# A change to a kernel

A Trainium2 kernel in raw Bass. Each change is traced through the code before it is run; then its result is given, and at the end why.

## The inputs

The reference program's inputs, by name, type and shape:

~~~text
L0_attn_x: float32 [8, 256, 128]
L0_attn_Wq: float32 [128, 1024]
L0_attn_Wk: float32 [128, 1024]
L0_attn_Wv: float32 [128, 1024]
L0_attn_Wo: float32 [1024, 128]
L0_attn_W_feat: float32 [64, 128]
L0_ffn_expert_sel: float32 [32, 128]
L0_ffn_keys: float32 [32, 128, 64]
L0_ffn_values: float32 [32, 64, 128]
L1_attn_ln0_w: float32 [128]
L1_attn_ln0_b: float32 [128]
L1_attn_ln1_w: float32 [4, 128]
L1_attn_ln1_b: float32 [4, 128]
L1_attn_ln2_w: float32 [4, 128]
L1_attn_ln2_b: float32 [4, 128]
L1_attn_time_decay: float32 [4, 128]
L1_attn_time_first: float32 [4, 128]
L1_attn_tmk: float32 [4, 128]
L1_attn_tmv: float32 [4, 128]
L1_attn_tmr: float32 [4, 128]
L1_attn_Wk: float32 [4, 128, 128]
L1_attn_Wv: float32 [4, 128, 128]
L1_attn_Wr: float32 [4, 128, 128]
L1_attn_Wo: float32 [4, 128, 128]
L1_attn_cmk: float32 [4, 128]
L1_attn_cmr: float32 [4, 128]
L1_attn_Wck: float32 [4, 512, 128]
L1_attn_Wcv: float32 [4, 128, 512]
L1_attn_Wcr: float32 [4, 128, 128]
L1_ffn_gate_w: float32 [16, 128]
L1_ffn_w_gate: float32 [16, 128, 64]
L1_ffn_w_up: float32 [16, 128, 64]
L1_ffn_w_down: float32 [16, 64, 128]
L1_ffn_sw_gate: float32 [128, 64]
L1_ffn_sw_up: float32 [128, 64]
L1_ffn_sw_down: float32 [64, 128]
~~~

## The kernel

This version passes the check below. Parts that the changes do not touch are left out, as marked.

~~~python
from contextlib import ExitStack
import concourse.bass as bass
from concourse import mybir
F32 = mybir.dt.float32
BF16 = mybir.dt.bfloat16
ALU = mybir.AluOpType
ACT = mybir.ActivationFunctionType
AX = mybir.AxisListType
P = 128
B, T = 8, 256
N = B * T
G = 512
NG = N // G
NT = G // P
SEQ = G // T
H, HD, NF = 16, 64, 128
NP = H // 2
E0, K0 = 32, 4
C0 = E0 // 2
E1, K1 = 16, 8
C1 = E1 // 2 + 1
L = 4
FC = 4
T1 = T + 1
NVEC = 12
LNW, LNB, MK, MV, MR, DECAY, FIRST, LN2W, LN2B, CMK, CMR = range(11)
LN_EPS = 1e-5
DEN_EPS = 1e-6 * NF
NORM_EPS2 = 1e-24
SIG_MIN = -80.0
FAR = -1e38
TAKEN = 3e38
UNUSED = -3e38
SEMS = [
    "x_in", "wqkv_in", "wfeat_in", "wo_in", "const_in", "sel0_in", "keys_in", "vals_in", "wrwkv_in", "vec_in",
    "rgate_in", "wgu_in", "wdn_in", "shared_in", "esel_in", "sel1_in",
    "ln_centered", "ln_squared", "ln_var", "ln_logged", "ln_rstd", "ln_normed",
    "const_ready", "sel_ready", "ones_ready",
    "ng_ready", "v_done", "v_evac", "proj_done", "stack_odd", "stack_even", "odd_copied", "feat_done", "feat_exp",
    "score_done", "masked", "av_done", "den_ready", "ynormed", "yt_done", "yt_copied", "wo_done", "x1_added",
# ... lines 41 to 54 left out
def two_blocks(nc, ins, out):
    with ExitStack() as ctx:
        def sb(name, shape, dt=F32):
            return ctx.enter_context(nc.sbuf_tensor(name, shape, dt))
        S = {name: ctx.enter_context(nc.semaphore(name)) for name in SEMS}
        bank = [ctx.enter_context(nc.psum_tensor(f"bank{i}", [P, G], F32)) for i in range(8)]
        x = sb("x", [P, N])
        nrm = sb("nrm", [P, N])
        ng = sb("ng", [P, G])
# ... lines 64 to 71 left out
        keys = big[:, 0:E0 * 64]
# ... lines 73 to 76 left out
        wgu = big[:, 4096:4096 + 2 * C1 * P].rearrange("p (s e) -> p s e", s=2)
        wdn = big[:, 4096 + 2 * C1 * P:4096 + 2 * C1 * P + C1 * P].rearrange("p (c d) -> p c d", c=C1)
        sel = sb("sel", [3 * E0, C0 * P], BF16)
# ... lines 80 to 82 left out
        gt = sb("gt", [3 * E0, N], BF16)
# ... lines 84 to 112 left out
        def ones_half(n):
            return minus_half[:, 0:n]
        def dec_col(l):
            return expdec[:, l:l + 1]
        def fixed(eng):
            eng.wait_ge(S["const_in"], 16)
        def Ccol(i):
            return vec[:, L, i:i + 1]
# ... lines 121 to 123 left out
        def _(sp):
            sp.dma_start(x[:, :], dram["x"]).then_inc(S["x_in"], 16)
            sp.dma_start(consts[:, :], dram["consts"]).then_inc(S["const_in"], 16)
            sp.dma_start(wv[:, :], dram["wv"]).then_inc(S["wqkv_in"], 16)
            sp.dma_start(wq[:, :], dram["wq"]).then_inc(S["wqkv_in"], 16)
            sp.dma_start(wk[:, :], dram["wk"]).then_inc(S["wqkv_in"], 16)
            sp.dma_start(wfeat[:, :, :], dram["wfeat"]).then_inc(S["wfeat_in"], 16)
            sp.dma_start(wo[:, :, :], dram["wo"]).then_inc(S["wo_in"], 16)
            sp.dma_start(vec[:, :, :], dram["vec"]).then_inc(S["vec_in"], 16)
            sp.dma_start(esel[:, :], dram["esel"]).then_inc(S["esel_in"], 16)
            sp.dma_start(self32[:, :], dram["sel0"]).then_inc(S["sel0_in"], 16)
            sp.dma_start(keys, dram["keys"]).then_inc(S["keys_in"], 16)
            sp.dma_start(vals, dram["vals"]).then_inc(S["vals_in"], 16)
            sp.dma_start(wrwkv[:, :, :, :], dram["wrwkv"]).then_inc(S["wrwkv_in"], 16)
            sp.dma_start(rgate[:, :], dram["rgate"]).then_inc(S["rgate_in"], 16)
            sp.dma_start(wgu, dram["wgu"]).then_inc(S["wgu_in"], 16)
            sp.dma_start(wdn, dram["wdn"]).then_inc(S["wdn_in"], 16)
            sp.wait_ge(S["sel_ready"], 1)
            sp.dma_start(self32[0:3 * E1, 0:(C1 - 1) * P], dram["sel1"]).then_inc(S["sel1_in"], 16)
            with sp.Fori(0, NG) as g:
                sp.wait_ge(S["y_added"], g + 1)
                sp.dma_start(out[:, bass.ds(g * G, G)], x[:, bass.ds(g * G, G)]).then_inc(S["out_stored"], 16)
            sp.wait_ge(S["out_stored"], 16 * NG)
        rs = sb("rs", [P, N])
        h1 = stack[:, :, :, :].rearrange("p a b c -> p (a b c)")[:, 0:SEQ * T1].rearrange("p (s t) -> p s t", s=SEQ)
        h2 = stack[:, :, :, :].rearrange("p a b c -> p (a b c)")[:, 1024:1024 + SEQ * T1].rearrange("p (s t) -> p s t", s=SEQ)
        fb = feat[:, :, :, :, :].rearrange("p a b c d -> p (a b c) d")
        va = v_aug[:, :, :, :].rearrange("p a b c -> p (a b c)")
# ... lines 152 to 185 left out
        def seqs(ap):
            return ap.rearrange("p (s t) -> p s t", s=SEQ)
        def cur(buf):
            return buf.rearrange("p (s t) -> p s t", s=SEQ)[:, :, 1:T1]
        def prev(buf):
            return buf.rearrange("p (s t) -> p s t", s=SEQ)[:, :, 0:T]
        ITEMS = L * NG
        STEPS = ITEMS + 2
        @block.tensor
        def _(pe):
            def layernorm(first, src, ready):
                for g in range(NG):
                    ready(pe, g)
                    pe.matmul(bank[g][:, :], center, src[:, g * G:(g + 1) * G], start=True,
                              stop=True).then_inc(S["ln_centered"], 1)
                for g in range(NG):
                    pe.wait_ge(S["ln_squared"], first + g + 1)
                    pe.matmul(bank[4 + g][:, :], mean, lnsq[:, g, :], start=True,
                              stop=True).then_inc(S["ln_var"], 1)
            pe.wait_ge(S["const_in"], 16)
            pe.wait_ge(S["x_in"], 16)
            layernorm(0, x, lambda e, g: None)
            pe.wait_ge(S["ln_normed"], NG)
            pe.wait_ge(S["wqkv_in"], 48)
            pe.wait_ge(S["wfeat_in"], 16)
            pe.wait_ge(S["wo_in"], 16)
            PROJ, FEAT, SC, AV, YT, OUT = (0, 1), (2, 3), 4, 5, 6, 7
            with pe.Fori(0, NG) as g:
                pe.wait_ge(S["ng_ready"], g + 1)
                for u in range(2 * NT):
                    if u < 2:
                        pe.wait_ge(S["stack_odd"], 16 * g)
                        pe.wait_ge(S["stack_even"], 16 * g)
                    else:
                        pe.wait_ge(S["v_evac"], 8 * g + u - 1)
                    pe.matmul(bank[PROJ[u % 2]][:, :], ng[:, (u // 2) * P:(u // 2 + 1) * P],
                              wv[:, (u % 2) * G:(u % 2 + 1) * G], start=True, stop=True).then_inc(S["v_done"], 1)
                def proj(p, s):
                    if p == 0:
                        pe.wait_ge(S["v_evac"], 8 * g + 7 + s)
                    else:
                        pe.wait_ge(S["stack_odd"], 16 * g + 2 * (p - 1) + s + 1)
                        pe.wait_ge(S["stack_even"], 16 * g + 2 * (p - 1) + s + 1)
                    w = wq if s == 0 else wk
                    pe.matmul(bank[PROJ[s]][:, :], w[:, p * P:(p + 1) * P], ng[:, :], start=True,
                              stop=True).then_inc(S["proj_done"], 1)
                def features(p, s, h):
                    f = 4 * p + 2 * s + h
                    pe.wait_ge(S["stack_odd"], 16 * g + 2 * p + s + 1)
                    pe.wait_ge(S["stack_even"], 16 * g + 2 * p + s + 1)
                    pe.wait_ge(S["feat_exp"], 32 * g + max(f - 1, 0))
                    pe.matmul(bank[FEAT[f % 2]][:, :], wfeat[:, h, :], stack[:, s, h, :], start=True,
                              stop=True).then_inc(S["feat_done"], 1)
                def score(p, i):
                    b, h = i // 2, i % 2
                    fq, fk = feat[:, p % 2, 0, h, :], feat[:, p % 2, 1, h, :]
                    pe.wait_ge(S["feat_exp"], 32 * g + 4 * p + 4)
                    pe.wait_ge(S["masked"], 32 * g + 4 * p + i)
                    pe.matmul(bank[SC][:, 0:T], fk[:, b * T:b * T + P], fq[:, b * T:(b + 1) * T],
# ... lines 245 to 247 left out
                def attend(p, b):
                    pe.wait_ge(S["masked"], 32 * g + 4 * p + 2 * b + 2)
                    pe.wait_ge(S["ynormed"], 16 * g + 2 * p + b)
                    W = HD + 1
                    for h in range(2):
                        sc = scores[:, 2 * b + h, :]
                        o = bank[AV][:, 2 * h * W:(2 * h + 1) * W]
                        pe.matmul(o, sc[:, 0:P], v_aug[:, 2 * b, 2 * p + h, :], start=True, stop=True)
                        o = bank[AV][:, (2 * h + 1) * W:(2 * h + 2) * W]
                        pe.matmul(o, sc[:, P:2 * P], v_aug[:, 2 * b, 2 * p + h, :], start=True, stop=False)
                        mm = pe.matmul(o, sc[:, 2 * P:3 * P], v_aug[:, 2 * b + 1, 2 * p + h, :],
                                       start=False, stop=True)
                    mm.then_inc(S["av_done"], 1)
# ... lines 261 to 267 left out
                def project_out(p):
# ... lines 269 to 271 left out
                    pe.matmul(bank[OUT][:, :], wo[:, p, :], yt[:, :], start=(p == 0),
                              stop=(p == NP - 1)).then_inc(S["wo_done"], 1)
                pe.wait_ge(S["v_evac"], 8 * g + 8)
                for p in range(NP + 2):
                    a, c, d = p < NP, 1 <= p <= NP, p >= 2
# ... lines 277 to 296 left out
                        features(p, 0, 1)
                        features(p, 1, 0)
                    if c:
                        attend(p - 1, 1)
                    if a:
                        features(p, 1, 1)
            pe.wait_ge(S["x1_added"], NG)
            layernorm(NG, x, lambda e, g: None)
            pe.wait_ge(S["ln_normed"], 2 * NG)
            pe.wait_ge(S["esel_in"], 16)
            def routing(base, cols, E, w):
                with pe.Fori(0, NG) as g:
                    pe.wait_ge(S["rng_ready"], base + g + 1)
                    pe.wait_ge(S["logit_copied"], base + g)
                    if E == E1:
                        pe.wait_ge(S["sq_ready"], g + 1)
                    for t in range(NT):
                        mm = pe.matmul(bank[0][:, t * cols:t * cols + E], ng[:, t * P:(t + 1) * P], w,
                                       start=True, stop=True)
                        if E == E1:
                            mm = pe.matmul(bank[0][:, t * cols + E:t * cols + E + 1], lnsq[:, 0, t * P:(t + 1) * P],
                                           ones[:, 0:1], start=True, stop=True)
                    mm.then_inc(S["logit_done"], 1)
                    fixed(pe)
                    pe.wait_ge(S["parts_ready"], base + g + 1)
                    pe.wait_ge(S["gt_copied"], base + g)
                    for t in range(NT):
                        mm = pe.transpose(bank[1][0:3 * E, :].bitcast(BF16)[:, t * P:(t + 1) * P],
                                          parts[:, t, 0:3 * E], identb[:, :])
                    mm.then_inc(S["gt_done"], 1)
            routing(0, E0, E0, esel[:, :])
            pe.wait_ge(S["gt_copied"], NG)
            pe.wait_ge(S["keys_in"], 16)
            pe.wait_ge(S["vals_in"], 16)
            pe.wait_ge(S["sel_ready"], 1)
            with pe.Fori(0, NG) as g:
                def up(c):
                    pe.wait_ge(S["relu_done"], 16 * g + max(c - 1, 0))
                    pe.matmul(bank[2 + c % 2][:, :], keys[:, c * P:(c + 1) * P], nrm[:, bass.ds(g * G, G)],
                              start=True, stop=True).then_inc(S["up_done"], 1)
                    pe.wait_ge(S["h_done"], 16 * g + max(c - 1, 0))
                    pe.matmul(bank[4 + c % 2][:, :], sel[:, c * P:(c + 1) * P], gt[:, bass.ds(g * G, G)],
                              start=True, stop=True).then_inc(S["gbc_done"], 1)
                def down(c):
                    if c == 0:
                        pe.wait_ge(S["x2_added"], g)
                    pe.wait_ge(S["h_done"], 16 * g + c + 1)
                    pe.matmul(bank[6][:, :], vals[:, c, :], hh[:, c % 3, :], start=(c == 0),
                              stop=(c == C0 - 1)).then_inc(S["down_done"], 1)
                for c in range(C0 + 2):
                    if c < C0:
                        up(c)
                    if c >= 2:
                        down(c - 2)
            pe.wait_ge(S["x2_added"], NG)
            layernorm(2 * NG, x, lambda e, g: None)
            layernorm(3 * NG, nrm, lambda e, g: e.wait_ge(S["ln_normed"], 3 * NG if g == 0 else 3 * NG))
            pe.wait_ge(S["wrwkv_in"], 16)
            pe.wait_ge(S["ln_normed"], 4 * NG)
            CEN1, CEN2, VAR, OV, KCR, RCV = 0, 1, 2, 3, 4, 5
            def enter_a(n):
# ... lines 358 to 366 left out
            def enter_b(n):
                pe.wait_ge(S["squared1"], n + 1)
                if n >= 3:
                    pe.wait_ge(S["logged2"], n - 2)
                pe.matmul(bank[VAR][:, :], mean, sq1, start=True, stop=True).then_inc(S["var1"], 1)
# ... lines 372 to 387 left out
            def leave_o(n):
                pe.wait_ge(S["rw_done"], n + 1)
                pe.wait_ge(S["v_copied"], min(n + 2, ITEMS))
                pe.matmul(bank[OV][:, :], wrwkv[:, n // NG, 3, :], rw, start=True, stop=True).then_inc(S["o_done"], 1)
# ... lines 392 to 398 left out
            def leave_b(n):
                pe.wait_ge(S["squared2"], n + 1)
                pe.wait_ge(S["logged1"], min(n + 3, ITEMS))
                pe.matmul(bank[VAR][:, :], mean, sq2, start=True, stop=True).then_inc(S["var2"], 1)
# ... lines 403 to 435 left out
            pe.wait_ge(S["x3_added"], NG)
            layernorm(4 * NG, x, lambda e, g: None)
            pe.wait_ge(S["ln_normed"], 5 * NG)
            pe.wait_ge(S["gw_sq"], 1)
            pe.matmul(bank[7][:, 0:E1], ones, msk[:, 0, 0:E1], start=True, stop=True).then_inc(S["gw_ss"], 1)
            routing(NG, E1 + 1, E1, rgate[:, :])
            pe.wait_ge(S["gt_copied"], 2 * NG)
            pe.wait_ge(S["wgu_in"], 16)
            pe.wait_ge(S["wdn_in"], 16)
            pe.wait_ge(S["sel_ready"], 2)
            with pe.Fori(0, NG) as g:
                def up1(c):
                    m = P
                    fixed(pe)
                    pe.wait_ge(S["silu_done"], C1 * g + max(c - 1, 0))
                    pe.matmul(bank[0 + c % 2][0:m, :], wgu[:, 0, c * P:c * P + m], nrm[:, bass.ds(g * G, G)],
                              start=True, stop=True).then_inc(S["g_done"], 1)
                    fixed(pe)
                    pe.wait_ge(S["su_done"], C1 * g + max(c - 1, 0))
                    pe.matmul(bank[2 + c % 2][0:m, :], wgu[:, 1, c * P:c * P + m], nrm[:, bass.ds(g * G, G)],
                              start=True, stop=True).then_inc(S["u_done"], 1)
                    if c < C1 - 1:
                        fixed(pe)
                        pe.wait_ge(S["h1_done"], C1 * g + max(c - 1, 0))
                        pe.matmul(bank[4 + c % 2][:, :], sel[0:3 * E1, c * P:(c + 1) * P],
                                  gt[0:3 * E1, bass.ds(g * G, G)], start=True, stop=True).then_inc(S["cbc_done"], 1)
                def down1(c):
                    m = P
                    if c == 0:
                        pe.wait_ge(S["y_added"], g)
                    pe.wait_ge(S["h1_done"], C1 * g + c + 1)
                    pe.matmul(bank[6][:, :], wdn[0:m, c, :], hh[0:m, c % 3, :], start=(c == 0),
                              stop=(c == C1 - 1)).then_inc(S["down1_done"], 1)
                for c in range(C1 + 2):
                    if c < C1:
# ... lines 471 to 474 left out
        def _(act):
            nc.scalar.preload_act_table_set("natural_log_exp_and_others")
            act.wait_ge(S["vec_in"], 16)
            def layernorm(first):
                for g in range(NG):
                    act.wait_ge(S["ln_centered"], first + g + 1)
                    if first:
                        act.wait_ge(S["ln_var"], first)
                    act.activation(lnsq[:, g, :], bank[g][:, :], ACT.Square).then_inc(S["ln_squared"], 1)
                for g in range(NG):
                    act.wait_ge(S["ln_var"], first + g + 1)
                    if first:
                        act.wait_ge(S["ln_normed"], first)
                    act.activation(lnr[:, g, :], bank[4 + g][:, :], ACT.Ln, bias=Ccol(0)).then_inc(S["ln_logged"], 1)
                for g in range(NG):
                    act.wait_ge(S["ln_logged"], first + g + 1)
                    act.activation(lnr[:, g, :], lnr[:, g, :], ACT.Exp, scale=-0.5).then_inc(S["ln_rstd"], 1)
            layernorm(0)
            PROJ, FEAT = (0, 1), (2, 3)
            with act.Fori(0, NG) as g:
                def squares(p, s):
                    act.wait_ge(S["proj_done"], 16 * g + 2 * p + s + 1)
                    act.wait_ge(S["feat_done"], 32 * g + (4 * (p - 1) + 2 * s + 2 if p else 0))
                    act.activation(stack[0:64, s, 0, :], bank[PROJ[s]][0:64, :], ACT.Identity)
                    act.activation(stack[64:128, s, 0, :], bank[PROJ[s]][0:64, :],
                                   ACT.Square).then_inc(S["stack_even"], 1)
                def exps(p):
                    for f in range(4 * p, 4 * p + 4):
                        act.wait_ge(S["feat_done"], 32 * g + f + 1)
                        act.wait_ge(S["score_done"], 32 * g + (4 * (p - 1) if p >= 2 else 0))
                        act.activation(feat[:, p % 2, (f // 2) % 2, f % 2, :], bank[FEAT[f % 2]][:, :],
                                       ACT.Exp).then_inc(S["feat_exp"], 1)
                for p in range(NP):
                    squares(p, 0)
                    squares(p, 1)
                    exps(p)
            layernorm(NG)
            def routing(base, E, src):
                with act.Fori(0, NG) as g:
                    if E == E1:
                        act.wait_ge(S["rng_ready"], base + g + 1)
                        act.wait_ge(S["logit_done"], base + g)
                        act.activation(lnsq[:, 0, :], ng[:, :], ACT.Square).then_inc(S["sq_ready"], 1)
                        act.wait_ge(S["logit_scaled"], 2 * g + 2)
                    else:
                        act.wait_ge(S["logit_bounded"], base + g + 1)
                    act.wait_ge(S["gate_sum"], base + g)
                    act.activation(ex[:, :, 0:E], src[:, :, 0:E], ACT.Exp, scale=-1.0).then_inc(S["gate_exp"], 1)
            routing(0, E0, gn)
            with act.Fori(0, NG) as g:
                for c in range(C0):
                    act.wait_ge(S["up_done"], 16 * g + c + 1)
                    act.wait_ge(S["h_done"], 16 * g + max(c - 1, 0))
                    act.activation(hr[:, c % 2, :], bank[2 + c % 2][:, :], ACT.Relu).then_inc(S["relu_done"], 1)
            layernorm(2 * NG)
            layernorm(3 * NG)
# ... lines 531 to 536 left out
            def enter_sq(n):
                act.wait_ge(S["centered1"], n + 1)
                if n >= 1:
                    act.wait_ge(S["var1"], n)
                act.activation(sq1, bank[0][:, :], ACT.Square).then_inc(S["squared1"], 1)
# ... lines 542 to 591 left out
            def leave_sq(n):
                act.wait_ge(S["centered2"], n + 1)
                if n >= 1:
                    act.wait_ge(S["var2"], n)
                act.activation(sq2, bank[1][:, :], ACT.Square).then_inc(S["squared2"], 1)
# ... lines 597 to 611 left out
            def leave_relu(n):
                act.wait_ge(S["cr_done"], n + 1)
                if n >= 1:
                    act.wait_ge(S["cr_sum"], n)
                act.activation(ecr, bank[4][:, :], ACT.Identity).then_inc(S["cr_copied"], 1)
                for j in range(FC):
                    act.wait_ge(S["ck_done"], 4 * n + j + 1)
                    if n >= 1:
                        act.wait_ge(S["cv_done"], n)
                    act.activation(ckr[:, j, :], bank[6 + j % 2][:, :], ACT.Relu).then_inc(S["ck_relu"], 1)
                act.wait_ge(S["cr_bounded"], n + 1)
                act.activation(ecr, ecr, ACT.Exp, scale=-1.0).then_inc(S["cr_exp"], 1)
# ... lines 624 to 637 left out
                if a:
                    enter_evac(s)
                if c:
                    leave_relu(s - 2)
            layernorm(4 * NG)
            routing(NG, E1, lg)
            with act.Fori(0, NG) as g:
                for c in range(C1):
                    m = P
                    act.wait_ge(S["g_done"], C1 * g + c + 1)
                    act.wait_ge(S["su_done"], C1 * g + max(c - 1, 0))
                    act.activation(hr[0:m, c % 2, :], bank[0 + c % 2][0:m, :], ACT.Silu).then_inc(S["silu_done"], 1)
        @block.gpsimd
        def _(pool):
            pool.wait_ge(S["sel0_in"], 16)
            pool.tensor_copy(sel[:, :], self32[:, :]).then_inc(S["sel_ready"], 1)
            with pool.Fori(0, NG) as g:
                pool.wait_ge(S["ln_normed"], NG)
                pool.wait_ge(S["proj_done"], 16 * g)
                pool.tensor_copy(ng[:, :], nrm[:, bass.ds(g * G, G)]).then_inc(S["ng_ready"], 1)
            def routing(base):
                with pool.Fori(0, NG) as g:
                    pool.wait_ge(S["ln_normed"], 2 * NG if base == 0 else 5 * NG)
                    pool.wait_ge(S["logit_done"], base + g)
                    if base:
                        pool.wait_ge(S["sq_ready"], g)
                    pool.tensor_copy(ng[:, :], nrm[:, bass.ds(g * G, G)]).then_inc(S["rng_ready"], 1)
                    if base:
                        pool.wait_ge(S["ss_guard"], g + 1)
                        pool.wait_ge(S["logit_scaled"], 2 * g)
                        pool.tensor_tensor(gsr[:, :], gsum[:, :], ones_half(NT), ALU.pow).then_inc(S["ss_inv"], 1)
            routing(0)
            pool.wait_ge(S["x2_added"], NG)
            pool.memset(h1[:, :, 0:1], 0.0)
            pool.memset(h2[:, :, 0:1], 0.0)
            for i in range(2):
                pool.memset(kp[i].rearrange("p (s t) -> p s t", s=SEQ)[:, :, 0:1], FAR)
            pool.memset(e3b[:, :], 0.0)
            pool.memset(e4b[:, :], 0.0)
# ... lines 677 to 680 left out
            def enter(n):
                pool.wait_ge(S["affined1"], n + 1)
                if n >= 1:
                    pool.wait_ge(S["mixed1"], 3 * n)
                pool.tensor_tensor(seqs(dif1), h1[:, :, 1:T1], h1[:, :, 0:T], ALU.subtract).then_inc(S["diff1"], 1)
# ... lines 686 to 703 left out
            def leave(n):
                pool.wait_ge(S["affined2"], n + 1)
                if n >= 1:
                    pool.wait_ge(S["mixed2"], 2 * n)
                pool.tensor_tensor(seqs(dif2), h2[:, :, 1:T1], h2[:, :, 0:T], ALU.subtract).then_inc(S["diff2"], 1)
            def bound_r(n):
                pool.wait_ge(S["r_copied"], n + 1)
                pool.tensor_scalar(er[n % 2], er[n % 2], SIG_MIN, None, ALU.max).then_inc(S["r_bounded"], 1)
            def squares(n):
                pool.wait_ge(S["cr_copied"], n + 1)
                pool.tensor_scalar(ecr, ecr, SIG_MIN, None, ALU.max).then_inc(S["cr_bounded"], 1)
                for j in range(FC):
                    pool.wait_ge(S["ck_relu"], 4 * n + j + 1)
                    pool.tensor_tensor(ckr[:, j, :], ckr[:, j, :], ckr[:, j, :], ALU.mult).then_inc(S["ck_squared"], 1)
# ... lines 718 to 731 left out
            pool.wait_ge(S["x3_added"], NG)
            pool.tensor_copy(sel[0:3 * E1, 0:(C1 - 1) * P], self32[0:3 * E1, 0:(C1 - 1) * P]).then_inc(S["sel_ready"], 1)
            pool.wait_ge(S["gw_guard"], 1)
            pool.tensor_tensor(gn[:, 3, 0:E1], gn[:, 2, 0:E1], ones_half(E1), ALU.pow).then_inc(S["gw_inv"], 1)
            routing(NG)
        @block.vector
        def _(dve):
            def layernorm(first, g_src=None):
                for g in range(NG):
                    dve.wait_ge(S["ln_rstd"], first + g + 1)
                    dve.tensor_tensor(nrm[:, g * G:(g + 1) * G], bank[g][:, :], lnr[:, g, :],
                                      ALU.mult).then_inc(S["ln_normed"], 1)
# ... lines 744 to 746 left out
            dve.memset(lg[:, :, :], UNUSED)
            dve.memset(top2[:, :, :], UNUSED)
            dve.memset(v_aug[:, :, :, HD:HD + 1], 1.0).then_inc(S["const_ready"], 1)
            dve.wait_ge(S["const_ready"], 1)
            layernorm(0)
            PROJ, SC, AV, YT, OUT = (0, 1), 4, 5, 6, 7
            with dve.Fori(0, NG) as g:
                dve.wait_ge(S["av_done"], 16 * g)
                for u in range(2 * NT):
                    dve.wait_ge(S["v_done"], 8 * g + u + 1)
                    hv = H // 2
                    dve.tensor_copy(v_aug[:, u // 2, (u % 2) * hv:(u % 2 + 1) * hv, 0:HD],
                                    bank[PROJ[u % 2]][:, :].rearrange("p (h e) -> p h e", h=hv)
                                    ).then_inc(S["v_evac"], 1)
                def copies(p, s):
                    dve.wait_ge(S["proj_done"], 16 * g + 2 * p + s + 1)
                    dve.wait_ge(S["feat_done"], 32 * g + (4 * (p - 1) + 2 * s + 2 if p else 0))
                    y = stack[64:128, s, 1, :]
                    dve.tensor_copy(y, bank[PROJ[s]][64:128, :]).then_inc(S["odd_copied"], 1)
                    dve.wait_ge(S["odd_copied"], 16 * g + 2 * p + s + 1)
                    dve.tensor_tensor(stack[0:64, s, 1, :], y, y, ALU.mult).then_inc(S["stack_odd"], 1)
                def mask(p, i):
                    dve.wait_ge(S["score_done"], 32 * g + 4 * p + i + 1)
                    dve.wait_ge(S["av_done"], 16 * g + (2 * (p - 1) + i // 2 + 1 if p else 0))
                    dve.tensor_tensor(scores[:, i, :], bank[SC][:, 0:3 * P], causal, ALU.mult).then_inc(S["masked"], 1)
                def normalise(p, b):
                    n = 2 * p + b
                    av = bank[AV][:, 0:4 * (HD + 1)].rearrange("p (h j e) -> p h j e", h=2, j=2)
                    dve.wait_ge(S["av_done"], 16 * g + n + 1)
                    dve.tensor_scalar(den[:, b, :], av[:, :, :, HD], DEN_EPS, None, ALU.add).then_inc(S["den_ready"], 1)
                    dve.wait_ge(S["den_ready"], 32 * g + 2 * n + 1)
                    dve.reciprocal(rden[:, b, :], den[:, b, :]).then_inc(S["den_ready"], 1)
                    dve.wait_ge(S["den_ready"], 32 * g + 2 * n + 2)
                    dve.wait_ge(S["yt_done"], 8 * g + p)
                    for h in range(2):
                        ins_ = dve.tensor_tensor(ynorm[:, 2 * b:2 * b + 2, h, :], av[:, h, :, 0:HD],
                                                 rden[:, b, 2 * h:2 * h + 2].unsqueeze(2).to_broadcast([P, 2, HD]),
                                                 ALU.mult)
                    ins_.then_inc(S["ynormed"], 1)
                def copy_yt(p):
                    dve.wait_ge(S["yt_done"], 8 * g + p + 1)
                    dve.wait_ge(S["wo_done"], 8 * g + p)
                    dve.tensor_copy(yt[:, :], bank[YT][:, :]).then_inc(S["yt_copied"], 1)
                for p in range(NP + 2):
                    a, c, d = p < NP, 1 <= p <= NP, p >= 2
# ... lines 792 to 801 left out
                    if c:
                        mask(p - 1, 2)
                        normalise(p - 1, 0)
                        mask(p - 1, 3)
                        normalise(p - 1, 1)
                dve.wait_ge(S["wo_done"], 8 * g + 8)
                xg = x[:, bass.ds(g * G, G)]
                dve.tensor_tensor(xg, bank[OUT][:, :], xg, ALU.add).then_inc(S["x1_added"], 1)
            layernorm(NG)
            def routing(base, E, K):
                with dve.Fori(0, NG) as g:
                    n = base + g + 1
                    dve.wait_ge(S["logit_done"], n)
                    dve.wait_ge(S["gate_exp"], base + g)
                    if E == E0:
                        dve.tensor_copy(lg[:, :, 0:E], bank[0][:, 0:NT * E].rearrange("p (t e) -> p t e", t=NT)
                                        ).then_inc(S["logit_copied"], 1)
                        dve.wait_ge(S["logit_copied"], n)
                        dve.tensor_scalar(gn[:, :, 0:E], lg[:, :, 0:E], SIG_MIN, None,
                                          ALU.max).then_inc(S["logit_bounded"], 1)
                    else:
                        raw = bank[0][:, 0:NT * (E + 1)].rearrange("p (t e) -> p t e", t=NT)
                        dve.tensor_scalar(gsum[:, :], raw[:, :, E], NORM_EPS2, None, ALU.max).then_inc(S["ss_guard"], 1)
                        dve.wait_ge(S["ss_inv"], g + 1)
                        dve.tensor_tensor(lg[:, :, 0:E], raw[:, :, 0:E],
                                          gsr[:, :].unsqueeze(2).to_broadcast([P, NT, E]),
                                          ALU.mult).then_inc(S["logit_scaled"], 1)
                        dve.wait_ge(S["logit_scaled"], 2 * g + 1)
                        dve.tensor_tensor(lg[:, :, 0:E], lg[:, :, 0:E],
                                          gn[:, 3, 0:E].unsqueeze(1).to_broadcast([P, NT, E]),
                                          ALU.mult).then_inc(S["logit_scaled"], 1)
                        dve.wait_ge(S["logit_scaled"], 2 * g + 2)
                        dve.sem_inc(S["logit_copied"], 1)
                        fixed(dve)
                        dve.wait_ge(S["logit_copied"], n)
                    for t in range(NT):
                        last = dve.max(top[:, t, :], lg[:, t, 0:E])
                    last.then_inc(S["top_found"], 1)
                    if K < 8:
                        dve.wait_ge(S["top_found"], n)
                        dve.tensor_copy(top2[:, :, 0:K], top[:, :, 0:K]).then_inc(S["top_packed"], 1)
                        fixed(dve)
# ... lines 844 to 854 left out
                    dve.tensor_scalar(msk[:, :, 0:E], repl[:, :, 0:E], TAKEN, None,
                                      ALU.is_equal).then_inc(S["gate_mask"], 1)
                    dve.wait_ge(S["gate_exp"], n)
                    dve.tensor_scalar(gs[:, :, 0:E], ex[:, :, 0:E], 1.0, None, ALU.add).then_inc(S["gate_sum"], 1)
                    dve.wait_ge(S["gate_sum"], n)
                    dve.reciprocal(gr[:, :, 0:E], gs[:, :, 0:E]).then_inc(S["gate_recip"], 1)
                    dve.wait_ge(S["gate_recip"], n)
                    dve.wait_ge(S["gate_mask"], n)
                    dve.tensor_tensor(gm[:, :, 0:E], gr[:, :, 0:E], msk[:, :, 0:E], ALU.mult).then_inc(S["gate_masked"], 1)
                    dve.wait_ge(S["gate_masked"], n)
                    gates = gm
                    if E == E1:
                        dve.tensor_reduce(gsum[:, :], gm[:, :, 0:E], AX.X, ALU.add).then_inc(S["gate_norm"], 1)
                        dve.wait_ge(S["gate_norm"], 3 * g + 1)
                        dve.reciprocal(den[:, 0, :], gsum[:, :]).then_inc(S["gate_norm"], 1)
                        dve.wait_ge(S["gate_norm"], 3 * g + 2)
                        dve.tensor_tensor(gr[:, :, 0:E], gm[:, :, 0:E],
                                          den[:, 0, :].unsqueeze(2).to_broadcast([P, NT, E]),
                                          ALU.mult).then_inc(S["gate_norm"], 1)
                        dve.wait_ge(S["gate_norm"], 3 * g + 3)
                        gates = gr
                    dve.wait_ge(S["gt_done"], base + g)
                    hi, mid, lo = (parts[:, :, i * E:(i + 1) * E] for i in range(3))
                    dve.tensor_copy(hi, gates[:, :, 0:E]).then_inc(S["part_hi"], 1)
                    dve.wait_ge(S["part_hi"], n)
                    dve.tensor_tensor(r1[:, :, 0:E], gates[:, :, 0:E], hi, ALU.subtract).then_inc(S["part_r1"], 1)
                    dve.wait_ge(S["part_r1"], n)
                    dve.tensor_copy(mid, r1[:, :, 0:E]).then_inc(S["part_mid"], 1)
                    dve.wait_ge(S["part_mid"], n)
                    dve.tensor_tensor(lo, r1[:, :, 0:E], mid, ALU.subtract).then_inc(S["parts_ready"], 1)
                    dve.wait_ge(S["gt_done"], n)
                    dve.tensor_copy(gt[0:3 * E, bass.ds(g * G, G)],
                                    bank[1][0:3 * E, :].bitcast(BF16)[:, 0:G]).then_inc(S["gt_copied"], 1)
            routing(0, E0, K0)
            with dve.Fori(0, NG) as g:
                for c in range(C0):
                    dve.wait_ge(S["relu_done"], 16 * g + c + 1)
                    dve.wait_ge(S["gbc_done"], 16 * g + c + 1)
                    dve.wait_ge(S["down_done"], 16 * g + max(c - 2, 0))
                    dve.tensor_tensor(hh[:, c % 3, :], bank[4 + c % 2][:, :], hr[:, c % 2, :],
                                      ALU.mult).then_inc(S["h_done"], 1)
                dve.wait_ge(S["down_done"], 16 * g + C0)
                xg = x[:, bass.ds(g * G, G)]
                dve.tensor_tensor(xg, bank[6][:, :], xg, ALU.add).then_inc(S["x2_added"], 1)
            layernorm(2 * NG)
            for g in range(NG):
                dve.wait_ge(S["ln_rstd"], 3 * NG + g + 1)
                dve.tensor_tensor(nrm[:, g * G:(g + 1) * G], bank[g][:, :], lnr[:, g, :],
                                  ALU.mult).then_inc(S["ln_normed"], 1)
# ... lines 904 to 907 left out
            def enter_norm(n):
                dve.wait_ge(S["rstd1"], n + 1)
                if n >= 1:
                    dve.wait_ge(S["affined1"], n)
                dve.tensor_tensor(hn1, bank[0][:, :], rs1, ALU.mult).then_inc(S["normed1"], 1)
# ... lines 913 to 990 left out
            def leave_norm(n):
                dve.wait_ge(S["rstd2"], n + 1)
                if n >= 1:
                    dve.wait_ge(S["affined2"], n)
                dve.tensor_tensor(hn2, bank[1][:, :], rs2, ALU.mult).then_inc(S["normed2"], 1)
# ... lines 996 to 1035 left out
            for g in range(NG):
                dve.wait_ge(S["x_out"], ITEMS - NG + g + 1)
                xg = x[:, g * G:(g + 1) * G]
                dve.tensor_tensor(xg, xg, rs[:, g * G:(g + 1) * G], ALU.add).then_inc(S["x3_added"], 1)
            layernorm(4 * NG)
            dve.wait_ge(S["rgate_in"], 16)
            dve.tensor_tensor(msk[:, 0, 0:E1], rgate[:, :], rgate[:, :], ALU.mult).then_inc(S["gw_sq"], 1)
            dve.wait_ge(S["gw_ss"], 1)
            dve.tensor_scalar(gn[:, 2, 0:E1], bank[7][:, 0:E1], NORM_EPS2, None, ALU.max).then_inc(S["gw_guard"], 1)
            dve.wait_ge(S["gw_inv"], 1)
            routing(NG, E1, K1)
            with dve.Fori(0, NG) as g:
                for c in range(C1):
                    m = P
                    n = C1 * g + c
                    dve.wait_ge(S["silu_done"], n + 1)
                    dve.wait_ge(S["u_done"], n + 1)
                    if c < C1 - 1:
                        dve.wait_ge(S["h1_done"], C1 * g + c)
                        dve.tensor_tensor(yt[:, :], bank[2 + c % 2][:, :], hr[:, c % 2, :], ALU.mult).then_inc(S["su_done"], 1)
                        dve.wait_ge(S["su_done"], n + 1)
                        dve.wait_ge(S["cbc_done"], (C1 - 1) * g + c + 1)
                        dve.wait_ge(S["down1_done"], C1 * g + max(c - 2, 0))
                        dve.tensor_tensor(hh[:, c % 3, :], bank[4 + c % 2][:, :], yt[:, :], ALU.mult).then_inc(S["h1_done"], 1)
                    else:
                        dve.wait_ge(S["down1_done"], C1 * g + c - 2)
                        dve.tensor_tensor(hh[0:m, c % 3, :], bank[2 + c % 2][0:m, :], hr[0:m, c % 2, :],
                                          ALU.mult).then_inc(S["su_done"], 1)
                        dve.wait_ge(S["su_done"], n + 1)
                        dve.sem_inc(S["h1_done"], 1)
                dve.wait_ge(S["down1_done"], C1 * g + C1)
                xg = x[:, bass.ds(g * G, G)]
                dve.tensor_tensor(xg, bank[6][:, :], xg, ALU.add).then_inc(S["y_added"], 1)
def arrays_for(inputs):
    import numpy as np
    f = lambda a: np.ascontiguousarray(a)
    i = {k: np.asarray(v) for k, v in inputs.items()}
    c = lambda k: i["L1_attn_" + k]
    eye = np.eye(P, dtype=np.float32)
    tri = np.triu(np.ones((P, P), np.float32))
    one = np.ones((P, P), np.float32)
    consts = np.concatenate([eye - one / P, one / P, eye, one, tri, one, tri], axis=1)
    def selector(E, chunks):
        s = np.zeros((3 * E, chunks * P), np.float32)
        for part in range(3):
            for e in range(E):
                s[part * E + e, e * 64:(e + 1) * 64] = 1.0
        return s
    wf = i["L0_attn_W_feat"]
    half = np.full((HD, NF), -0.5, np.float32)
    wfeat = np.stack([np.concatenate([wf, half]), np.concatenate([half, wf])], axis=1)
    lay = []
    for l in range(L):
        ws = [c("Wk")[l].T, c("Wv")[l].T, c("Wr")[l].T, c("Wo")[l].T]
        ws += [c("Wck")[l][j * P:(j + 1) * P].T for j in range(FC)]
        ws += [c("Wcr")[l].T]
        ws += [c("Wcv")[l][:, j * P:(j + 1) * P].T for j in range(FC)]
        lay.append(np.stack(ws, axis=1))
    wrwkv = np.stack(lay, axis=1)
    vec = np.zeros((P, L + 1, NVEC), np.float32)
    for l in range(L):
        for j, k in enumerate(("ln1_w", "ln1_b", "tmk", "tmv", "tmr", "time_decay", "time_first",
                               "ln2_w", "ln2_b", "cmk", "cmr")):
            vec[:, l, j] = c(k)[l]
    vec[:, L, 0] = LN_EPS
    vec[:, L, 1] = c("ln0_w")
    vec[:, L, 2] = c("ln0_b")
    m = lambda k: i["L1_ffn_" + k]
    ed = lambda a: a.transpose(1, 0, 2).reshape(P, E1 * 64)
    pad = np.zeros((P, 64), np.float32)
    wgu = np.stack([np.concatenate([ed(m("w_gate")), m("sw_gate"), pad], axis=1),
                    np.concatenate([ed(m("w_up")), m("sw_up"), pad], axis=1)], axis=1)
    wdn = np.zeros((P, C1, P), np.float32)
    wdn[:, :C1 - 1] = m("w_down").reshape(C1 - 1, P, P).transpose(1, 0, 2)
    wdn[:64, C1 - 1] = m("sw_down")
    return {k: f(v) for k, v in {
        "x": i["L0_attn_x"].transpose(2, 0, 1).reshape(P, N),
        "consts": consts,
        "wq": i["L0_attn_Wq"], "wk": i["L0_attn_Wk"], "wv": i["L0_attn_Wv"],
        "wfeat": wfeat,
        "wo": i["L0_attn_Wo"].reshape(NP, P, P).transpose(1, 0, 2),
        "vec": vec,
        "esel": i["L0_ffn_expert_sel"].T,
        "sel0": selector(E0, C0),
        "keys": i["L0_ffn_keys"].transpose(1, 0, 2).reshape(P, E0 * 64),
        "vals": i["L0_ffn_values"].reshape(C0, P, P).transpose(1, 0, 2),
        "wrwkv": wrwkv,
        "rgate": m("gate_w").T,
        "wgu": wgu, "wdn": wdn,
        "sel1": selector(E1, C1 - 1),
    }.items()}
def kernel(**inputs):
# ... lines 1128 to 1134 left out
    for name, a in laid.items():
        arrays[f"in_{name}_dram"] = a
        args[name] = nc.dram_tensor(f"in_{name}_dram", a.shape, _mybir.dt.from_np(a.dtype), kind="ExternalInput").ap()
    out = nc.dram_tensor("out_dram", (P, N), F32, kind="ExternalOutput").ap()
# ... lines 1139 to 1143 left out
~~~

## The check

Each version is built for the chip and then run in the instruction-level simulator with its race detector on. The run must end, and the outputs must be finite and agree with the reference within bounds. A version can fail by a data race, a semaphore race, a deadlock, NaN or inf, wrong values, a read of memory that it has not written, or a refusal by the build. The simulator fills memory that was never written with NaN and refuses most reads of bytes that still belong to an earlier tile. The race detector takes semaphore waits and drains, with what follows from them, as order. Queue order serves between TensorE's matmuls and transposes, except in the row-tile case below; on another engine it does not order a compute instruction's write after an earlier compute instruction's read, whatever the distance. It also counts as data races, when nothing orders them, two engines on one PSUM bank and 32-partition quadrant, reads included; two matmuls from different row tiles of one tiling mode into one bank and quadrant; and two Pool instructions in which different Q7 cores both read or both write the same 16 partitions, the cores being counted from each operand's start partition. A wait on an engine's compute instruction covers its earlier compute instructions. Most reads of SBUF or PSUM bytes last written under another tensor's name are refused, padding included.

## Change 1, to the kernel above

~~~diff
--- before.py
+++ after.py
@@ -31,6 +31,21 @@
 FAR = -1e38
 TAKEN = 3e38
 UNUSED = -3e38
+PER_GROUP = [
+    (2 * NT, ["v_done", "v_evac"]),
+    (NP, ["yt_done", "yt_copied", "wo_done"]),
+    (16, ["proj_done", "stack_odd", "stack_even", "odd_copied", "av_done", "ynormed",
+         "up_done", "gbc_done", "relu_done", "h_done", "down_done"]),
+    (32, ["feat_done", "feat_exp", "score_done", "masked", "den_ready"]),
+    (C1, ["g_done", "u_done", "silu_done", "su_done", "h1_done", "down1_done"]),
+    (C1 - 1, ["cbc_done"]),
+    (3, ["gate_norm"]),
+    (2, ["logit_scaled"]),
+    (1, ["ng_ready", "x1_added", "x2_added", "y_added", "rng_ready", "logit_done", "logit_copied", "logit_bounded",
+        "top_found", "top_packed", "top_replaced", "gate_exp", "gate_sum", "gate_recip", "gate_mask",
+        "gate_masked", "part_hi", "part_r1", "part_mid", "parts_ready", "gt_done", "gt_copied", "sq_ready",
+        "ss_guard", "ss_inv"]),
+]
 SEMS = [
     "x_in", "wqkv_in", "wfeat_in", "wo_in", "const_in", "sel0_in", "keys_in", "vals_in", "wrwkv_in", "vec_in",
     "rgate_in", "wgu_in", "wdn_in", "shared_in", "esel_in", "sel1_in",
@@ -140,9 +155,9 @@
             sp.dma_start(wdn, dram["wdn"]).then_inc(S["wdn_in"], 16)
             sp.wait_ge(S["sel_ready"], 1)
             sp.dma_start(self32[0:3 * E1, 0:(C1 - 1) * P], dram["sel1"]).then_inc(S["sel1_in"], 16)
-            with sp.Fori(0, NG) as g:
+            with sp.Fori(1, NG + 1) as g:
                 sp.wait_ge(S["y_added"], g + 1)
-                sp.dma_start(out[:, bass.ds(g * G, G)], x[:, bass.ds(g * G, G)]).then_inc(S["out_stored"], 16)
+                sp.dma_start(out[:, bass.ds((g - 1) * G, G)], x[:, bass.ds((g - 1) * G, G)]).then_inc(S["out_stored"], 16)
             sp.wait_ge(S["out_stored"], 16 * NG)
         rs = sb("rs", [P, N])
         h1 = stack[:, :, :, :].rearrange("p a b c -> p (a b c)")[:, 0:SEQ * T1].rearrange("p (s t) -> p s t", s=SEQ)
@@ -210,7 +225,7 @@
             pe.wait_ge(S["wfeat_in"], 16)
             pe.wait_ge(S["wo_in"], 16)
             PROJ, FEAT, SC, AV, YT, OUT = (0, 1), (2, 3), 4, 5, 6, 7
-            with pe.Fori(0, NG) as g:
+            with pe.Fori(1, NG + 1) as g:
                 pe.wait_ge(S["ng_ready"], g + 1)
                 for u in range(2 * NT):
                     if u < 2:
@@ -300,12 +315,12 @@
                         attend(p - 1, 1)
                     if a:
                         features(p, 1, 1)
-            pe.wait_ge(S["x1_added"], NG)
+            pe.wait_ge(S["x1_added"], NG + 1)
             layernorm(NG, x, lambda e, g: None)
             pe.wait_ge(S["ln_normed"], 2 * NG)
             pe.wait_ge(S["esel_in"], 16)
             def routing(base, cols, E, w):
-                with pe.Fori(0, NG) as g:
+                with pe.Fori(1, NG + 1) as g:
                     pe.wait_ge(S["rng_ready"], base + g + 1)
                     pe.wait_ge(S["logit_copied"], base + g)
                     if E == E1:
@@ -325,17 +340,17 @@
                                           parts[:, t, 0:3 * E], identb[:, :])
                     mm.then_inc(S["gt_done"], 1)
             routing(0, E0, E0, esel[:, :])
-            pe.wait_ge(S["gt_copied"], NG)
+            pe.wait_ge(S["gt_copied"], NG + 1)
             pe.wait_ge(S["keys_in"], 16)
             pe.wait_ge(S["vals_in"], 16)
             pe.wait_ge(S["sel_ready"], 1)
-            with pe.Fori(0, NG) as g:
+            with pe.Fori(1, NG + 1) as g:
                 def up(c):
                     pe.wait_ge(S["relu_done"], 16 * g + max(c - 1, 0))
-                    pe.matmul(bank[2 + c % 2][:, :], keys[:, c * P:(c + 1) * P], nrm[:, bass.ds(g * G, G)],
+                    pe.matmul(bank[2 + c % 2][:, :], keys[:, c * P:(c + 1) * P], nrm[:, bass.ds((g - 1) * G, G)],
                               start=True, stop=True).then_inc(S["up_done"], 1)
                     pe.wait_ge(S["h_done"], 16 * g + max(c - 1, 0))
-                    pe.matmul(bank[4 + c % 2][:, :], sel[:, c * P:(c + 1) * P], gt[:, bass.ds(g * G, G)],
+                    pe.matmul(bank[4 + c % 2][:, :], sel[:, c * P:(c + 1) * P], gt[:, bass.ds((g - 1) * G, G)],
                               start=True, stop=True).then_inc(S["gbc_done"], 1)
                 def down(c):
                     if c == 0:
@@ -348,7 +363,7 @@
                         up(c)
                     if c >= 2:
                         down(c - 2)
-            pe.wait_ge(S["x2_added"], NG)
+            pe.wait_ge(S["x2_added"], NG + 1)
             layernorm(2 * NG, x, lambda e, g: None)
             layernorm(3 * NG, nrm, lambda e, g: e.wait_ge(S["ln_normed"], 3 * NG if g == 0 else 3 * NG))
             pe.wait_ge(S["wrwkv_in"], 16)
@@ -439,26 +454,26 @@
             pe.wait_ge(S["gw_sq"], 1)
             pe.matmul(bank[7][:, 0:E1], ones, msk[:, 0, 0:E1], start=True, stop=True).then_inc(S["gw_ss"], 1)
             routing(NG, E1 + 1, E1, rgate[:, :])
-            pe.wait_ge(S["gt_copied"], 2 * NG)
+            pe.wait_ge(S["gt_copied"], 2 * NG + 1)
             pe.wait_ge(S["wgu_in"], 16)
             pe.wait_ge(S["wdn_in"], 16)
             pe.wait_ge(S["sel_ready"], 2)
-            with pe.Fori(0, NG) as g:
+            with pe.Fori(1, NG + 1) as g:
                 def up1(c):
                     m = P
                     fixed(pe)
                     pe.wait_ge(S["silu_done"], C1 * g + max(c - 1, 0))
-                    pe.matmul(bank[0 + c % 2][0:m, :], wgu[:, 0, c * P:c * P + m], nrm[:, bass.ds(g * G, G)],
+                    pe.matmul(bank[0 + c % 2][0:m, :], wgu[:, 0, c * P:c * P + m], nrm[:, bass.ds((g - 1) * G, G)],
                               start=True, stop=True).then_inc(S["g_done"], 1)
                     fixed(pe)
                     pe.wait_ge(S["su_done"], C1 * g + max(c - 1, 0))
-                    pe.matmul(bank[2 + c % 2][0:m, :], wgu[:, 1, c * P:c * P + m], nrm[:, bass.ds(g * G, G)],
+                    pe.matmul(bank[2 + c % 2][0:m, :], wgu[:, 1, c * P:c * P + m], nrm[:, bass.ds((g - 1) * G, G)],
                               start=True, stop=True).then_inc(S["u_done"], 1)
                     if c < C1 - 1:
                         fixed(pe)
                         pe.wait_ge(S["h1_done"], C1 * g + max(c - 1, 0))
                         pe.matmul(bank[4 + c % 2][:, :], sel[0:3 * E1, c * P:(c + 1) * P],
-                                  gt[0:3 * E1, bass.ds(g * G, G)], start=True, stop=True).then_inc(S["cbc_done"], 1)
+                                  gt[0:3 * E1, bass.ds((g - 1) * G, G)], start=True, stop=True).then_inc(S["cbc_done"], 1)
                 def down1(c):
                     m = P
                     if c == 0:
@@ -491,7 +506,7 @@
                     act.activation(lnr[:, g, :], lnr[:, g, :], ACT.Exp, scale=-0.5).then_inc(S["ln_rstd"], 1)
             layernorm(0)
             PROJ, FEAT = (0, 1), (2, 3)
-            with act.Fori(0, NG) as g:
+            with act.Fori(1, NG + 1) as g:
                 def squares(p, s):
                     act.wait_ge(S["proj_done"], 16 * g + 2 * p + s + 1)
                     act.wait_ge(S["feat_done"], 32 * g + (4 * (p - 1) + 2 * s + 2 if p else 0))
@@ -510,7 +525,7 @@
                     exps(p)
             layernorm(NG)
             def routing(base, E, src):
-                with act.Fori(0, NG) as g:
+                with act.Fori(1, NG + 1) as g:
                     if E == E1:
                         act.wait_ge(S["rng_ready"], base + g + 1)
                         act.wait_ge(S["logit_done"], base + g)
@@ -521,7 +536,7 @@
                     act.wait_ge(S["gate_sum"], base + g)
                     act.activation(ex[:, :, 0:E], src[:, :, 0:E], ACT.Exp, scale=-1.0).then_inc(S["gate_exp"], 1)
             routing(0, E0, gn)
-            with act.Fori(0, NG) as g:
+            with act.Fori(1, NG + 1) as g:
                 for c in range(C0):
                     act.wait_ge(S["up_done"], 16 * g + c + 1)
                     act.wait_ge(S["h_done"], 16 * g + max(c - 1, 0))
@@ -641,7 +656,7 @@
                     leave_relu(s - 2)
             layernorm(4 * NG)
             routing(NG, E1, lg)
-            with act.Fori(0, NG) as g:
+            with act.Fori(1, NG + 1) as g:
                 for c in range(C1):
                     m = P
                     act.wait_ge(S["g_done"], C1 * g + c + 1)
@@ -649,25 +664,28 @@
                     act.activation(hr[0:m, c % 2, :], bank[0 + c % 2][0:m, :], ACT.Silu).then_inc(S["silu_done"], 1)
         @block.gpsimd
         def _(pool):
+            for count, names in PER_GROUP:
+                for name in names:
+                    pool.sem_inc(S[name], count)
             pool.wait_ge(S["sel0_in"], 16)
             pool.tensor_copy(sel[:, :], self32[:, :]).then_inc(S["sel_ready"], 1)
-            with pool.Fori(0, NG) as g:
+            with pool.Fori(1, NG + 1) as g:
                 pool.wait_ge(S["ln_normed"], NG)
                 pool.wait_ge(S["proj_done"], 16 * g)
-                pool.tensor_copy(ng[:, :], nrm[:, bass.ds(g * G, G)]).then_inc(S["ng_ready"], 1)
+                pool.tensor_copy(ng[:, :], nrm[:, bass.ds((g - 1) * G, G)]).then_inc(S["ng_ready"], 1)
             def routing(base):
-                with pool.Fori(0, NG) as g:
+                with pool.Fori(1, NG + 1) as g:
                     pool.wait_ge(S["ln_normed"], 2 * NG if base == 0 else 5 * NG)
                     pool.wait_ge(S["logit_done"], base + g)
                     if base:
                         pool.wait_ge(S["sq_ready"], g)
-                    pool.tensor_copy(ng[:, :], nrm[:, bass.ds(g * G, G)]).then_inc(S["rng_ready"], 1)
+                    pool.tensor_copy(ng[:, :], nrm[:, bass.ds((g - 1) * G, G)]).then_inc(S["rng_ready"], 1)
                     if base:
                         pool.wait_ge(S["ss_guard"], g + 1)
                         pool.wait_ge(S["logit_scaled"], 2 * g)
                         pool.tensor_tensor(gsr[:, :], gsum[:, :], ones_half(NT), ALU.pow).then_inc(S["ss_inv"], 1)
             routing(0)
-            pool.wait_ge(S["x2_added"], NG)
+            pool.wait_ge(S["x2_added"], NG + 1)
             pool.memset(h1[:, :, 0:1], 0.0)
             pool.memset(h2[:, :, 0:1], 0.0)
             for i in range(2):
@@ -750,7 +768,7 @@
             dve.wait_ge(S["const_ready"], 1)
             layernorm(0)
             PROJ, SC, AV, YT, OUT = (0, 1), 4, 5, 6, 7
-            with dve.Fori(0, NG) as g:
+            with dve.Fori(1, NG + 1) as g:
                 dve.wait_ge(S["av_done"], 16 * g)
                 for u in range(2 * NT):
                     dve.wait_ge(S["v_done"], 8 * g + u + 1)
@@ -805,11 +823,11 @@
                         mask(p - 1, 3)
                         normalise(p - 1, 1)
                 dve.wait_ge(S["wo_done"], 8 * g + 8)
-                xg = x[:, bass.ds(g * G, G)]
+                xg = x[:, bass.ds((g - 1) * G, G)]
                 dve.tensor_tensor(xg, bank[OUT][:, :], xg, ALU.add).then_inc(S["x1_added"], 1)
             layernorm(NG)
             def routing(base, E, K):
-                with dve.Fori(0, NG) as g:
+                with dve.Fori(1, NG + 1) as g:
                     n = base + g + 1
                     dve.wait_ge(S["logit_done"], n)
                     dve.wait_ge(S["gate_exp"], base + g)
@@ -883,10 +901,10 @@
                     dve.wait_ge(S["part_mid"], n)
                     dve.tensor_tensor(lo, r1[:, :, 0:E], mid, ALU.subtract).then_inc(S["parts_ready"], 1)
                     dve.wait_ge(S["gt_done"], n)
-                    dve.tensor_copy(gt[0:3 * E, bass.ds(g * G, G)],
+                    dve.tensor_copy(gt[0:3 * E, bass.ds((g - 1) * G, G)],
                                     bank[1][0:3 * E, :].bitcast(BF16)[:, 0:G]).then_inc(S["gt_copied"], 1)
             routing(0, E0, K0)
-            with dve.Fori(0, NG) as g:
+            with dve.Fori(1, NG + 1) as g:
                 for c in range(C0):
                     dve.wait_ge(S["relu_done"], 16 * g + c + 1)
                     dve.wait_ge(S["gbc_done"], 16 * g + c + 1)
@@ -894,7 +912,7 @@
                     dve.tensor_tensor(hh[:, c % 3, :], bank[4 + c % 2][:, :], hr[:, c % 2, :],
                                       ALU.mult).then_inc(S["h_done"], 1)
                 dve.wait_ge(S["down_done"], 16 * g + C0)
-                xg = x[:, bass.ds(g * G, G)]
+                xg = x[:, bass.ds((g - 1) * G, G)]
                 dve.tensor_tensor(xg, bank[6][:, :], xg, ALU.add).then_inc(S["x2_added"], 1)
             layernorm(2 * NG)
             for g in range(NG):
@@ -1044,7 +1062,7 @@
             dve.tensor_scalar(gn[:, 2, 0:E1], bank[7][:, 0:E1], NORM_EPS2, None, ALU.max).then_inc(S["gw_guard"], 1)
             dve.wait_ge(S["gw_inv"], 1)
             routing(NG, E1, K1)
-            with dve.Fori(0, NG) as g:
+            with dve.Fori(1, NG + 1) as g:
                 for c in range(C1):
                     m = P
                     n = C1 * g + c
@@ -1064,7 +1082,7 @@
                         dve.wait_ge(S["su_done"], n + 1)
                         dve.sem_inc(S["h1_done"], 1)
                 dve.wait_ge(S["down1_done"], C1 * g + C1)
-                xg = x[:, bass.ds(g * G, G)]
+                xg = x[:, bass.ds((g - 1) * G, G)]
                 dve.tensor_tensor(xg, bank[6][:, :], xg, ALU.add).then_inc(S["y_added"], 1)
 def arrays_for(inputs):
     import numpy as np
~~~

### Trace

1. The diff, in order.
- `PER_GROUP`: counts 8, 8 (`NP`), 16, 32, 9 (`C1`), 8 (`C1 - 1`), 3, 2, 1 with semaphore names.
- SP: the store loop runs 1..4, with its slices of `out` and `x` at `(g - 1) * G`.
- PE: attention, routing, FFN and final FFN loops run 1..4; the slices of `nrm` and `gt` move. Waits after loops become `x1_added` 5, `gt_copied` 5, `x2_added` 5, `gt_copied` 9.
- ACT: four loops are renumbered, with no slices.
- Pool: a `sem_inc` for every listed name comes first; the loops over `nrm` and `ng` are renumbered; the `x2_added` wait becomes 5.
- DVE: attention, routing, FFN and final FFN loops are renumbered; the slices of `x` and `gt` move.

2. Slices. Is every byte range unchanged? For g = 1, 2, 4, `bass.ds((g - 1) * G, G)` starts at 0, 512 and 1536, with the last end at 2048 = N. The old loop had 0, 512 and 1536 for g = 0, 1, 3. No printed loop keeps a slice at `g * G` over a register g. The slices that stay at `g * G` are in Python loops, among them `layernorm`, the x3 addition and the reads of `rs`. Those start at 0 as before. In bounds, same bytes. The new operands have the old shapes, dtypes and memories, so engine legality does not move.

3. Attention counts. Semaphores per group: `v_done`/`v_evac` 2*NT = 8; `proj_done` 2 per p over 8 p = 16; features 4 per p = 32; masks 32; `av_done` and `ynormed` 2 per p = 16; `den_ready` two per normalise, 16 normalises = 32; `yt_done`, `yt_copied` and `wo_done` 8; `stack_*` and `odd_copied` 16. The table matches. At g = 1, PE waits `ng_ready` >= 2, being 1 from `sem_inc` plus 1 from the copy. Its first matmul waits `stack_odd` >= 16, met by the preset alone. DVE waits `v_done` >= 9 for u = 0, met by preset 8 plus PE's first. At u = 2 PE waits `v_evac` >= 9: preset 8 plus the evacuation of u = 0, which frees bank 0. At g = 4, u = 7 DVE waits 40 = 8 + 32. The final `x1_added` is 1 + 4 = 5, and PE waits for 5.

4. Group seam. Pool at g = 2 waits `proj_done` >= 32, which is preset 16 plus all 16 of the first group, before it overwrites `ng`. The v matmuls of that group come earlier on PE, and a wait on PE's later instruction covers them. DVE at g = 2 waits `av_done` >= 32 before rewriting `v_aug`. Same strength as the old 16.

5. First routing, base 0. `n = base + g + 1` runs 2..5. `logit_done` starts at 1, so 2..5. `gate_exp` is waited at `base + g` = 1 on the first trip, by preset, and 4 at the last. PE waits `logit_copied` >= 1 first, then 2. ACT waits `logit_bounded` >= 2 and `gate_sum` >= 1. `gt_done` >= 1 before `parts` is written, then `gt_done` >= 2 after the transposes. All end at 5. PE waits `gt_copied` >= 5 before reading `gt`.

6. Second routing, base 4. Is the preset counted twice? It is added once in the whole kernel, and base stays NG. The first trip asks n = 6: the state after routing one is 5, plus one = 6. The last n is 9 = 1 + 8, and PE asks `gt_copied` >= 9. Pool asks `logit_done` >= 5, the whole of routing one. The semaphores numbered only by g start fresh: `sq_ready` 1 then 2, asked `g + 1` = 2; `ss_guard` and `ss_inv` the same. `logit_scaled` preset 2: DVE asks 3 after the first product and 4 after the second, ACT asks 4, and Pool asks 2 on the first trip and 4 on the second. `gate_norm` preset 3: asks 4, 5, 6; on the last trip 13, 14, 15 = 3 + 12. `logit_copied` also takes DVE's `sem_inc`, one per group. Part of routing (lines 844 to 854) is left out; the table does name `top_packed` and `top_replaced`.

7. FFNs. First: 16 per group, the last `down_done` ask is 80 = 16 + 64, and `x2_added` is 5 at the end, as both PE and Pool now ask. PE's `down(0)` asks `x2_added` >= g: 1 first by preset, 2 after the first addition. Second: `C1` = 9. `silu_done`, `su_done`, `h1_done`, `down1_done`, `g_done` and `u_done` gain 9 per group, and `n = C1 * g + c` gives 9 first, ask n + 1 = 10 = 9 + 1; the last is 45 = 9 + 36. `cbc_done` gains 8: ask 9 first, 40 last. `y_added`: SP asks 2..5, final count 5. At g = 4, c = 8, `down1_done` is asked at 42, preset 9 + 27 + 6. Correct buffer reuse of `hh[:, c % 3, :]`.

8. Names missing from the table or listed wrongly? `x3_added`, `ln_*`, `sel_ready`, `gw_*` and `out_stored` are counted outside register loops or against constants, and are absent from it. `out_stored` is incremented 16 four times and asked 64. `den` serves both phases, but `den_ready` is incremented only in attention. Every semaphore that a printed register loop compares with g is present.

9. Does a preset race with an ordinary increment? The presets precede Pool's first `tensor_copy` of `nrm`, whose `ng_ready` increment PE needs to pass 2. So all presets are ordered before PE's first group increment. ACT's first group increment follows `proj_done` >= 17, which needs a PE increment; DVE's follows `v_done` >= 9. Later phases inherit this. DVE's early `av_done` >= 16 could only be met by Pool: PE's first increment of it needs DVE's work. SP's `y_added` >= 2 needs DVE's first addition, since the preset is 1.

10. Is the tally at a sequencer increment a false completion signal? The Trainium skill's PSUM page warns that an increment on a sequencer-only instruction does not show that earlier engine work finished. Here the presets stand for no work: they come before Pool's first compute instruction, and each wait that they alone meet was a wait for 0 before. The warning does not bite.

11. Deadlock. Pool issues the presets with no wait before them. Then `sel0_in` and `ln_normed` >= 4 come from SP and DVE; neither needs a preset for `layernorm(0)`. No new cycle.

12. Left out: part of `score`, `project_out`, the RWKV helpers and lines 904 to 907 and 531 to 536, where an absolute wait on a preset semaphore would be one group's count short. The printed lines show none. Builder: `8 * g + u - 1` already subtracts on a register expression, so `(g - 1) * G` uses the same operations, though the Trainium skill does not say how many registers it costs.

13. Weighing. No fault follows from the printed lines. The riskiest access is the first group's use of preset semaphores by DVE and PE, closed by `ng_ready` >= 2 behind all of Pool's `sem_inc` and by `v_done` >= 9 for DVE. The forecast is a pass, with residual risk in left-out waits and builder handling of the expression.

Verdict before the run: it passes the check (chance of passing: 86 in 100).

### Result

The version passed the check.

## Why change 1 passed

A near version deadlocked:

~~~text
DeadlockException: Deadlock detected!
simulate(): machine quiescent with 10 timeline(s) still parked — deadlock:
  Core 0: PE waits for DVE, DVE waits for PE.
  The program has branches, so an instruction said to be still to come may never run.
  Core 0: PE is stuck at I-131 (Matmult, kernel.py:235): v_evac (Sem127) is 0 and must be >= 9. DVE I-4253 (TensorCopy, kernel.py:775) would add 1, but DVE is stuck at it; 7 more instructions would add to it.
  Core 0: DVE is stuck at I-4253 (TensorCopy, kernel.py:775): v_done (Sem126) is 2 and must be >= 9. PE I-122 (Matmult, kernel.py:235) adds 1 on each pass of its loop, and PE is stuck in that loop at I-131; 7 more instructions would add to it.
[cut]
~~~

From that version to this one:

~~~diff
--- before.py
+++ after.py
@@ -32,18 +32,19 @@
 TAKEN = 3e38
 UNUSED = -3e38
-PER_GROUP = {
-    8: ["v_done", "v_evac", "yt_done", "yt_copied", "wo_done"],
-    16: ["proj_done", "stack_odd", "stack_even", "odd_copied", "av_done", "ynormed",
-         "up_done", "gbc_done", "relu_done", "h_done", "down_done"],
-    32: ["feat_done", "feat_exp", "score_done", "masked", "den_ready"],
-    C1: ["g_done", "u_done", "silu_done", "su_done", "h1_done", "down1_done"],
-    C1 - 1: ["cbc_done"],
-    3: ["gate_norm"],
-    2: ["logit_scaled"],
-    1: ["ng_ready", "x1_added", "x2_added", "y_added", "rng_ready", "logit_done", "logit_copied", "logit_bounded",
+PER_GROUP = [
+    (2 * NT, ["v_done", "v_evac"]),
+    (NP, ["yt_done", "yt_copied", "wo_done"]),
+    (16, ["proj_done", "stack_odd", "stack_even", "odd_copied", "av_done", "ynormed",
+         "up_done", "gbc_done", "relu_done", "h_done", "down_done"]),
+    (32, ["feat_done", "feat_exp", "score_done", "masked", "den_ready"]),
+    (C1, ["g_done", "u_done", "silu_done", "su_done", "h1_done", "down1_done"]),
+    (C1 - 1, ["cbc_done"]),
+    (3, ["gate_norm"]),
+    (2, ["logit_scaled"]),
+    (1, ["ng_ready", "x1_added", "x2_added", "y_added", "rng_ready", "logit_done", "logit_copied", "logit_bounded",
         "top_found", "top_packed", "top_replaced", "gate_exp", "gate_sum", "gate_recip", "gate_mask",
         "gate_masked", "part_hi", "part_r1", "part_mid", "parts_ready", "gt_done", "gt_copied", "sq_ready",
-        "ss_guard", "ss_inv"],
-}
+        "ss_guard", "ss_inv"]),
+]
 SEMS = [
     "x_in", "wqkv_in", "wfeat_in", "wo_in", "const_in", "sel0_in", "keys_in", "vals_in", "wrwkv_in", "vec_in",
@@ -664,5 +665,5 @@
         @block.gpsimd
         def _(pool):
-            for count, names in PER_GROUP.items():
+            for count, names in PER_GROUP:
                 for name in names:
                     pool.sem_inc(S[name], count)
~~~

The table is where this renumbering could most easily break, because three of its counts are equal: `2 * NT` = 8, `NP` = 8 and `C1 - 1` = 8, with `C1 = E1 // 2 + 1` = 9. `PER_GROUP` is now a list of pairs and `for count, names in PER_GROUP:` visits every entry, so equal counts do not meet. `v_done` and `v_evac` start at 8 before Pool's first copy.

The near version used a dict. Its literal `8:` and its `C1 - 1:` are the same key, and Python keeps the later value. The names under `8:` were replaced by `["cbc_done"]`, so `v_done`, `v_evac`, `yt_done`, `yt_copied` and `wo_done` got no preset.

The message fits. The 16-count presets were intact, so `stack_odd` and `stack_even` let PE issue u = 0 and 1, and `v_done` is 2. At u = 2 PE needs `v_evac` >= 8 + 2 - 1 = 9, and it is 0. DVE's first evacuation needs `v_done` >= 8 + 0 + 1 = 9. Each engine waits for the other. With the presets, one matmul brings `v_done` to 9 and the first evacuation brings `v_evac` to 9.

The deciding rule is Python's for duplicate dict keys, applied to the code's constants. The message shows the missing counts.

On a chip. No chip run of this version is shown, and a pass in the simulator leaves that open.

The trace in hindsight. Steps 1 and 3 decided it: step 1 lists 8, 8 and `C1 - 1` = 8 as separate entries, and step 3 recounts `v_done` 8 + 1 = 9 and `v_evac` 9, the values the near version lacked. The trace does not remark that equal counts would merge under a keyed table. Step 9's ordering of presets before the first group increments agrees with the race detector's clean run. Step 12 left two doubts, absolute waits in left-out lines and the builder's handling of `(g - 1) * G`; the pass settles both for the build and the simulator. Steps 6 and 12 rested partly on left-out lines.

To carry over. When semaphore presets for a renumbered loop come from a table, evaluate every symbolic count and check that the container keeps entries with equal counts. Then test the first trip's waits against the presets actually issued.
